# A change to a kernel

A Trainium2 kernel in raw Bass. Each change is traced through the code before it is run; then its result is given, and at the end why.

## The inputs

The reference program's inputs, by name, type and shape:

~~~text
x: float32 [16, 56, 128]
ctx_1024: float32 [16, 1500, 128]
mask_BxSxS2_ik1: int32 [16, 56, 1500]
g_xattn: float32 [2]
g_ffn: float32 [2]
L0_xattn_Wq: float32 [128, 128]
L0_xattn_bq: float32 [128]
L0_xattn_Wk: float32 [128, 128]
L0_xattn_bk: float32 [128]
L0_xattn_Wv: float32 [128, 128]
L0_xattn_bv: float32 [128]
L0_xattn_Wo: float32 [128, 128]
L0_xattn_bo: float32 [128]
L0_ffn_gate_w: float32 [128, 8]
L0_ffn_w1: float32 [8, 128, 512]
L0_ffn_b1: float32 [8, 512]
L0_ffn_w2: float32 [8, 512, 128]
L0_ffn_b2: float32 [8, 128]
L1_xattn_wq_kernel: float32 [128, 128]
L1_xattn_wq_bias: float32 [128]
L1_xattn_wk_kernel: float32 [128, 128]
L1_xattn_wk_bias: float32 [128]
L1_xattn_wv_kernel: float32 [128, 128]
L1_xattn_wv_bias: float32 [128]
L1_xattn_wo_kernel: float32 [128, 128]
L1_xattn_wo_bias: float32 [128]
L1_ffn_gate_W: float32 [128, 8]
L1_ffn_W1: float32 [8, 128, 64]
L1_ffn_b1: float32 [8, 64]
L1_ffn_W2: float32 [8, 64, 128]
L1_ffn_b2: float32 [8, 128]
L1_ffn_Ws1: float32 [128, 64]
L1_ffn_bs1: float32 [64]
L1_ffn_Ws2: float32 [64, 128]
L1_ffn_bs2: float32 [128]
L1_ffn_route_scale: float32 []
~~~

## The kernel

This version passes the check below. Parts that the changes do not touch are left out, as marked.

~~~python
from contextlib import ExitStack
import concourse.bass as bass
from concourse import mybir
ALU = mybir.AluOpType
ACT = mybir.ActivationFunctionType
AX = mybir.AxisListType
F32 = mybir.dt.float32
F16 = mybir.dt.float16
I32 = mybir.dt.int32
LAYERS = 2
B, S, D, S2 = 16, 56, 128, 1500
H = 16
HD = D // H
PAIRS = H // 2
PR = 2 * HD
G = B // 2
T = 2 * S
NB = LAYERS * B
KT, KP = 12, 125
CH, CW = 3, 500
KPC = CW // KP
KW = 128
VW = PR + 1
MASK0 = 3 * PR
SHIFT0 = MASK0 + S
ROWS = SHIFT0 + 2
SHIFT0_L0 = 3 * PR
ROWS_L0 = SHIFT0_L0 + 2
HALF = 64
HP = PAIRS // 2
SHW = CW // 2
# ... lines 32 to 36 left out
QK_SCALE = 4.0
EXP_SCALE = 1.0 / (QK_SCALE * QK_SCALE * float(HD) ** 0.5)
BIG = 32768.0
EPS = 1e-5
E0, F0C = 8, 4
E1, F1 = 8, 64
# ... lines 43 to 49 stand in the diff
    _at += _n
NCOLS = _at
BO, GX, GF, RS, NBC = 0, 2 * D, 2 * D + 2, 2 * D + 4, 2 * D + 5
# ... lines 53 to 58 left out
def has_q(s):
    return s % 2 == 1 and -1 <= s <= NB - 3
def has_a(s):
    return s % 2 == 1 and 3 <= s <= NB + 1
def has_f(s):
    return s % 2 == 0 and 4 <= s <= NB + 2
# ... lines 65 to 70 left out
def layer_of(n):
    return n // B
def tile_at(kt, lag):
    return (1, kt - lag) if kt >= lag else (2, kt - lag + KT)
def kv_uses(s):
    uses = []
# ... lines 77 to 88 stand in the diff
        uses += [(e - 2, f"h{e}", 1) for e in range(2, 8)]
    return uses
def fy_uses(s):
    uses = []
# ... lines 93 to 98 left out
    if has_a(s):
        uses += [(7, "y", 1), (9, "xT", 1), (10, "lg", 1)]
    if has_f(s):
        uses += [(7, "gT", 1)] + [(10, "y0", 0), (10, "y1", 1)]
    return sorted(uses, key=lambda u: u[0])
def issued_before(uses, s, kt):
# ... lines 105 to 113 stand in the diff
    return sum(u[2] if freed else 1 for t in range(-1, s) for u in uses(t))
def upto(uses, s, name, freed=False):
    n = before(uses, s, freed)
    for u in uses(s):
        n += u[2] if freed else 1
        if u[1] == name:
            return n
    raise KeyError((s, name))
def links(s):
    n = 0
# ... lines 124 to 130 stand in the diff
        n += 6 + 3 * (layer_of(s - 3) == 1)
    return n
def pool_links(s):
    n = 0
    if has_q(s):
# ... lines 136 to 143 left out
def opens_layer(n):
    return n in (B, B + 1)
# ... lines 146 to 152 stand in the diff
    def __init__(self, s):
        self.s = s
    def at(self, f):
        return f(self.s)
# ... lines 157 to 160 left out
def build(nc, x, ctxT, mask, wpack, bqrow, bcast, wo, bvc, w1_0, w2_0, b2_0, w1_1, w2_1, b2_1, ws2, bs1, out):
    with ExitStack() as ctx:
        def sb(name, shape, dt=F32):
            return ctx.enter_context(nc.sbuf_tensor(name, shape, dt))
        def ps(name, shape):
            return ctx.enter_context(nc.psum_tensor(name, shape, F32))
        def sem(name):
            return ctx.enter_context(nc.semaphore(name))
        W = sb("W", [128, NCOLS])
        def w(name):
            a, b = COLS[name]
            return W[:, a:b]
        bq_row = sb("bq_row", [1, LAYERS * D])
        bc = sb("bc", [128, NBC])
        gains = sb("gains", [128, 4])
        tbo = sb("tbo", [T, LAYERS, D])
        woE = sb("woE", [128, LAYERS, 2, D])
        bvE = sb("bvE", [128, LAYERS, 2])
# ... lines 179 to 192 left out
        X = sb("X", [T, G * D])
        C = sb("C", [128, S2])
        Chi = sb("Chi", [128, 2, S2], F16)
        Clo = sb("Clo", [128, 2, S2], F16)
        Whi = sb("Whi", [128, LAYERS, 2, D], F16)
        Wlo = sb("Wlo", [128, LAYERS, 2, D], F16)
# ... lines 199 to 201 left out
        kop = sb("kop", [128, 2, PAIRS, S2], F16)
        qmax = sb("qmax", [128, 2, PAIRS, 2, S], F16)
# ... lines 204 to 206 left out
        pick = sb("pick", [S, S], F16)
        shift_rows = sb("shift_rows", [2, SHW], F16)
        bkp = sb("bkp", [128, 2])
# ... lines 210 to 217 left out
        veq, rsq, rkq = sb("veq", [T, 1]), sb("rsq", [T, 1]), sb("rkq", [T, 1])
        vef, rsf = sb("vef", [T, 1]), sb("rsf", [T, 1])
# ... lines 220 to 227 stand in the diff
        ct = sb("ct", [2 * PAIRS, T], F16)
        OM = sb("OM", [128, 2, 2 * T])
        rden = sb("rden", [128, 2 * T])
        ON = sb("ON", [128, 2, 2, 2, S])
        XF = sb("XF", [T, D])
# ... lines 233 to 245 left out
        HR = sb("HR", [128, E0 * F0C, T])
        ysc = sb("ysc", [T, 2, 4, D])
        acc = sb("acc", [T, 2, D])
        pMX = ps("pMX", [128, 2, 512])
        pST = ps("pST", [128, 2, 512])
        pO = ps("pO", [128, 512])
# ... lines 252 to 264 stand in the diff
        init_w = sem("init_w")
        init_a = sem("init_a")
        init_dma = sem("init_dma")
        kop_in = [sem(f"kop_in{c}") for c in range(CH)]
        qmax_in = sem("qmax_in")
        qexp_in = [sem("qexp_in0"), sem("qexp_in1")]
        shift_in = sem("shift_in")
        mask_done, masksum_done, keep_done = sem("mask_done"), sem("masksum_done"), sem("keep_done")
        maskop_done = sem("maskop_done")
        khi_done, klo_done = sem("khi_done"), sem("klo_done")
        kv_ready, kv_free = sem("kv_ready"), sem("kv_free")
        mx_ready, max_done = sem("mx_ready"), sem("max_done")
        cc_ready = sem("cc_ready")
        st_ready, exp_done = sem("st_ready"), sem("exp_done")
        av_done, o_free = sem("av_done"), sem("o_free")
        fh_ready, fh_free = sem("fh_ready"), sem("fh_free")
        fy_ready, fy_free = sem("fy_ready"), sem("fy_free")
        statq_done, xnq_done = sem("statq_done"), sem("xnq_done")
        statf_done, xnf_done = sem("statf_done"), sem("xnf_done")
        on_done = sem("on_done")
        logit_done, gexp_done, gate_done = sem("logit_done"), sem("gexp_done"), sem("gate_done")
        ysum_done = sem("ysum_done")
        gelu_done = sem("gelu_done")
        x_done = sem("x_done")
        dve_link, pool_link = sem("dve_link"), sem("pool_link")
        stored = sem("stored")
        passed = sem("passed")
        block = ctx.enter_context(nc.Block())
        def apart(eng):
            eng.sem_inc(passed, 1)
# ... lines 295 to 334 stand in the diff
                    sp.dma_start(ws2b[:, :], ws2).then_inc(f_in, 16)
                    sp.dma_start(bs1b[:, :], bs1).then_inc(f_in, 16)
                    sp.dma_start(w1a[:, 0:E0 // 2, :], w1_0[0:E0 // 2].rearrange("e d f -> d e f")).then_inc(f_in, 16)
                    sp.dma_start(maskin[:, :], mask[0]).then_inc(mask_in, 16)
                if s == 2:
                    sp.dma_start(w1a[:, E0 // 2:, :], w1_0[E0 // 2:].rearrange("e d f -> d e f")).then_inc(f2_in, 16)
                    sp.dma_start(w1b[:, :, :], w1_1.rearrange("e d f -> d e f")).then_inc(f2_in, 16)
                    sp.dma_start(w2b[:, :, :], w2_1.rearrange("(c e) f d -> (e f) c d", e=2)).then_inc(f2_in, 16)
                if s == 3:
                    for half in (slice(0, E0 // 2), slice(E0 // 2, E0)):
                        sp.dma_start(w2a[:, half, :, :], w2_0[half].rearrange("e (c f) d -> f e c d", c=F0C)
                                     ).then_inc(f3_in, 16)
            def key_chunk(st, ahead, c):
                n, cols = st.s + ahead, slice(c * CW, (c + 1) * CW)
                dst = n % 2
                sp.wait_ge(klo_done, st.at(lambda s: CH * (s + ahead) + c + 1))
# ... lines 351 to 365 left out
                if n >= B:
                    half = S * (n % 2)
# ... lines 368 to 374 left out
            def step(st):
                s = st.s
                if has_m(s - 1):
                    sp.wait_ge(fy_free, st.at(lambda s: upto(fy_uses, s, "ct", True)))
                    apart(sp)
                    for h in range(2):
                        if layer_of(s - 1) == 0:
                            row = HALF * h + SHIFT0_L0
                            to = qexp[row:row + 2, (s - 1) % 2, 0:HP, :, :]
                        else:
                            to = qexp[SHIFT0:ROWS, (s - 1) % 2, HP * h:HP * (h + 1), :, :]
                        sp.dma_start(to.rearrange("r p j q -> r (p j q)"), ct[PAIRS * h:PAIRS * (h + 1), :]
                                     ).then_inc(shift_in, 16)
# ... lines 388 to 395 stand in the diff
                        sp.wait_ge(st_ready, st.at(lambda s: 2 * KT * (s - 1)))
                        apart(sp)
                    if layer_of(s) == 0:
                        for h in range(2):
                            rows = slice(HALF * h, HALF * h + SHIFT0_L0)
                            sp.dma_start(qexp[rows, s % 2, 0:HP, :, :], qmax[rows, s % 2, 0:HP, :, :]
                                         ).then_inc(qexp_in[s % 2], 16)
                    else:
                        sp.dma_start(qexp[0:SHIFT0, s % 2, :, :, :], qmax[0:SHIFT0, s % 2, :, :, :]
# ... lines 405 to 418 stand in the diff
                        sp.wait_ge(mx_ready, st.at(lambda s: NMAX * s))
# ... lines 420 to 441 stand in the diff
                    sp.dma_start(maskin[:, :], mask[(s + 3 - B) // 2]).then_inc(mask_in, 16)
                if has_k(s):
# ... lines 444 to 446 left out
            sp.wait_ge(x_done, 2 * G - 1)
            sp.dma_start(out[0:(G - 1) * T, :].rearrange("(g t) d -> t g d", g=G - 1),
                         X[:, 0:(G - 1) * D].rearrange("t (g d) -> t g d", g=G - 1)).then_inc(stored, 16)
            sp.wait_ge(x_done, 2 * G)
            sp.dma_start(out[(G - 1) * T:, :], X[:, (G - 1) * D:]).then_inc(stored, 16)
            sp.wait_ge(stored, 32)
        @block.gpsimd
        def _(pool):
            nc.gpsimd.memset(shift_rows[:, :], -1.0).then_inc(init_p, 1)
            pool.wait_ge(init_p, 1)
            nc.gpsimd.memset(shift_rows[0:1, :], -BIG).then_inc(init_p, 1)
            nc.gpsimd.memset(pick[:, :], 0.0).then_inc(init_p, 1)
            pool.wait_ge(init_p, 3)
            nc.gpsimd.affine_select(out=pick[:, :], in_=pick[:, :], compare_op=ALU.not_equal, fill=BIG,
                                    base=0, pattern=[[-1, S]], channel_multiplier=1).then_inc(init_p, 1)
            nc.gpsimd.memset(ident[:, :], 0.0).then_inc(init_p, 1)
            nc.gpsimd.memset(ident16[:, :], 0.0).then_inc(init_p, 1)
            nc.gpsimd.memset(sel[:, :], 0.0).then_inc(init_p, 1)
            nc.gpsimd.memset(mhalf[:, :], -0.5).then_inc(init_p, 1)
            nc.gpsimd.memset(keep[:, :], 1.0).then_inc(init_p, 1)
            pool.wait_ge(init_p, 9)
            for m in (ident, ident16):
                nc.gpsimd.affine_select(out=m[:, :], in_=m[:, :], compare_op=ALU.not_equal, fill=1.0,
                                        base=0, pattern=[[-1, 128]], channel_multiplier=1).then_inc(init_p, 1)
            nc.gpsimd.affine_select(out=sel[:, :].rearrange("p (g i) -> p g i", g=4),
                                    in_=sel[:, :].rearrange("p (g i) -> p g i", g=4),
                                    compare_op=ALU.not_equal, fill=1.0, base=-PR,
                                    pattern=[[-32, 4], [0, 32]], channel_multiplier=1).then_inc(init_p, 1)
            def links_before(s):
                return sum(pool_links(t) for t in range(-1, s))
            def low_part(st, c):
                if not has_k(st.s):
                    return
                cols = slice(c * CW, (c + 1) * CW)
                pool.wait_ge(kv_free, st.at(lambda s: upto(kv_uses, s, f"k{c}", True)))
# ... lines 482 to 485 left out
                nc.gpsimd.tensor_copy(khi[:, cols], kfull[:, c, :]).then_inc(khi_done, 1)
                pool.wait_ge(khi_done, st.at(lambda s: CH * (s + 1) + c + 1))
                nc.gpsimd.tensor_tensor(klo[:, cols], kfull[:, c, :], khi[:, cols], ALU.subtract).then_inc(klo_done, 1)
            def mask_part(st, c):
                if has_q(st.s) and st.s + 1 >= B:
                    cols = slice(c * CW, (c + 1) * CW)
# ... lines 492 to 494 left out
            def step(st):
                s = st.s
                linked = [0]
                def link(ins):
                    linked[0] += 1
                    ins.then_inc(pool_link, 1)
                    pool.wait_ge(pool_link, links_before(s) + linked[0])
# ... lines 502 to 533 left out
                if has_a(s):
# ... lines 535 to 541 left out
                    nc.gpsimd.tensor_scalar(xnf[:, :], XF[:, :], mvf[:, 0:1], rsf[:, :],
                                            ALU.subtract, ALU.mult).then_inc(xnf_done, 1)
                if has_end(s):
                    pool.wait_ge(fy_free, upto(fy_uses, s - 1, "y1", True))
                    apart(pool)
                    y0, y1 = ysc[:, 0, 0:2, :], ysc[:, 1, 0:2, :]
                    link(nc.gpsimd.tensor_tensor(y0, y0, ysc[:, 0, 2:4, :], ALU.add))
                    pool.wait_ge(fy_free, upto(fy_uses, s, "y3", True))
# ... lines 550 to 553 left out
                if has_mask(s):
                    pool.wait_ge(mask_in, 16 * (maskraw_count(s) + 1))
                    apart(pool)
                    nc.gpsimd.tensor_scalar(maskraw[:, :], maskin[:, :], 0, -BIG, ALU.is_equal, ALU.mult
                                            ).then_inc(mask_done, 1)
                assert linked[0] == pool_links(s), (s, linked[0], pool_links(s))
                if s <= NB - 3:
# ... lines 561 to 567 stand in the diff
                            apart(pool)
                        nc.gpsimd.tensor_copy(Chi[:, s % 2, cols], C[:, cols]).then_inc(chi_done, 1)
                        pool.wait_ge(chi_done, st.at(lambda s: CH * (s + 1) + c + 1))
                        nc.gpsimd.tensor_tensor(Clo[:, s % 2, cols], C[:, cols], Chi[:, s % 2, cols], ALU.subtract
                                                ).then_inc(ctx_split, 1)
# ... lines 573 to 585 stand in the diff
                    return
                slot = tile % RING
# ... lines 588 to 592 left out
            def step(st):
                s = st.s
                def evacuate(kt):
                    for use in [u[1] for u in kv_uses(s) if u[0] == kt]:
                        c = int(use[1])
                        act.wait_ge(kv_ready, st.at(lambda s: upto(kv_uses, s, use)))
# ... lines 599 to 604 stand in the diff
                            if s >= 2:
                                act.wait_ge(av_done, st.at(lambda s: KT * (s - 1)))
                            nc.scalar.activation(
                                V[0:KP, s % 2, 4 * c:4 * c + 4, :, 0:PR].rearrange("k t p i -> k (t p) i"),
                                pKV[0:KP, :].rearrange("k (m i) -> k m i", i=PR), ACT.Copy).then_inc(kv_free, 1)
                for kt in range(KT):
# ... lines 611 to 616 stand in the diff
                    exps(st, kt, 1)
                    if side_by_side and not (has_f(s) and kt == 10):
                        evacuate(kt)
                    if kt == 0 and has_q(s) and s + 1 >= B:
# ... lines 621 to 623 left out
                    if kt == 11 and has_a(s):
                        act.wait_ge(logit_done, st.at(lambda s: a_count(s) + 1))
                        if layer_of(s - 2) == 0:
                            nc.scalar.activation(ge[:, :], lg[:, :], ACT.Exp, bias=lneg[:, :], scale=1.0
                                                 ).then_inc(gexp_done, 1)
                        else:
                            nc.scalar.activation(ge[:, :], lg[:, :], ACT.Exp, scale=-1.0).then_inc(gexp_done, 1)
# ... lines 631 to 677 stand in the diff
                ig = ident[:, :].rearrange("p (g i) -> p g i", g=4)
                for k, (a, b) in enumerate(((0, HD), (HD, PR), (PR, PR + 1))):
                    nc.vector.tensor_reduce(rowmask[:, k:k + 1], ig[:, :, a:b], AX.XY, ALU.add).then_inc(init_l, 1)
                dve.wait_ge(init_l, 5)
                dve.wait_ge(wo_in, 16 * 8)
                dve.wait_ge(init_a, 1)
                for j in range(2):
                    for l in range(LAYERS):
                        for r in range(2):
                            nc.vector.tensor_scalar(bvm[:, l, r, j, :], ones[:, 0:S], rowmask[:, j:j + 1],
                                                    bvE[:, l, r:r + 1], ALU.mult, ALU.mult).then_inc(init_l, 1)
                    nc.vector.tensor_scalar(headmask[:, :, j, :], ones[:, :].rearrange("p (r q) -> p r q", r=2),
                                            rowmask[:, j:j + 1], rowmask[:, 2:3], ALU.mult, ALU.add).then_inc(init_l, 1)
                for l in range(LAYERS):
                    nc.vector.tensor_scalar(tbo[:, l, :], bc[0:T, BO + l * D:BO + (l + 1) * D], gains[0:T, l:l + 1], None,
                                            ALU.mult).then_inc(init_l, 1)
# ... lines 694 to 696 left out
            def step(st):
                s = st.s
                linked = [0]
                def link(ins, alone=False):
                    linked[0] += 1
                    k = linked[0]
                    ins.then_inc(dve_link, 1)
                    dve.wait_ge(dve_link, st.at(lambda s: links_before(s) + k))
                    if alone:
                        apart(dve)
# ... lines 707 to 710 left out
                def hidden(back, use):
                    e, t = int(use[1]), s - back
                    ready(fh_ready, fh_uses, back, use)
                    if layer_of(t - 2 if has_a(t) else t - 3) == 0:
                        nc.vector.tensor_tensor(
                            HR[:, F0C * e:F0C * (e + 1), :], pFH[:, 0:F0C * T].rearrange("p (c t) -> p c t", c=F0C),
                            w("b1_0")[:, F0C * e:F0C * (e + 1)].unsqueeze(2).broadcast_to([128, F0C, T]),
                            ALU.add).then_inc(fh_free, 1)
                    elif e == 0:
                        nc.vector.tensor_tensor(
                            HR[:, 0:4, :], pFH[:, 0:4 * T].rearrange("p (c t) -> p c t", c=4),
                            w("b1_1").unsqueeze(2).broadcast_to([128, 4, T]), ALU.add).then_inc(fh_free, 1)
                    else:
                        nc.vector.tensor_scalar(HR[0:F1, 4, :], pFH[0:F1, 0:T], bs1b[:, 0:1], None, ALU.add
                                                ).then_inc(fh_free, 1)
                def from_fh(back, use):
                    if use == "qT":
                        ready(fh_ready, fh_uses, back, use)
                        nc.vector.tensor_copy(xnqT[:, :], pFH[:, 0:T]).then_inc(fh_free, 1)
                        nc.vector.tensor_copy(keepT[:, :], pFH[0:1, 128:128 + T]).then_inc(fh_free, 1)
                    elif use == "q":
# ... lines 732 to 739 stand in the diff
                    ready(fy_ready, fy_uses, back, use)
                    l = layer_of(s - back - 2)
                    if use == "ct":
                        if s > 1:
                            dve.wait_ge(shift_in, 32 * (s - 1))
                        nc.vector.tensor_copy(ct[:, :], pFY[0:2 * PAIRS, 0:T // 2].bitcast(F16)).then_inc(fy_free, 1)
# ... lines 746 to 749 left out
                    elif use == "y":
                        if s >= 5:
                            dve.wait_ge(xnf_done, a_count(s))
                            dve.wait_ge(fy_ready, upto(fy_uses, s - 2, "xT"))
# ... lines 754 to 806 left out
                for kt in range(KT):
# ... lines 808 to 839 left out
                    if has_end(s) and kt == 11:
                        dve.wait_ge(ysum_done, end_count(s) + 1)
                        dve.wait_ge(fy_free, upto(fy_uses, s, "yb", True))
                        g = 2 + layer_of(s - 4)
                        nc.vector.scalar_tensor_tensor(out=xg((s - 5) // 2), in0=acc[:, 1, :],
                                                       scalar=gains[0:T, g:g + 1], in1=acc[:, 0, :],
                                                       op0=ALU.mult, op1=ALU.add).then_inc(x_done, 1)
                    if has_q(s) and kt == 1:
                        if s + 1 >= B:
# ... lines 849 to 856 stand in the diff
                                                ).then_inc(keep_done, 1)
                assert linked[0] == links(s), (s, linked[0], links(s))
# ... lines 859 to 869 stand in the diff
            def score_half(st, kt, h):
                back, tile = tile_at(kt, E_LAG)
# ... lines 872 to 879 left out
                for i in range(HP):
                    if layer_of(n) == 0:
                        rows, slot = slice(HALF * h, HALF * h + ROWS_L0), i
                    else:
                        rows, slot = slice(0, ROWS), HP * h + i
# ... lines 885 to 908 left out
            def max_scores(st, m):
                n, b = st.s, st.s % 2
                c, i = divmod(m, PAIRS)
                if m == 0:
                    pe.wait_ge(qmax_in, q_total(n))
# ... lines 914 to 917 left out
                if layer_of(n) == 0:
                    h = 1 - m % 2
                    rows, slot = slice(HALF * h, HALF * h + SHIFT0_L0), i // 2
                else:
                    rows, slot = slice(0, SHIFT0), i
                nc.tensor.matmul(pMX[0:T, m % 2, 0:CW], qmax[rows, b, slot, :, :].rearrange("r j q -> r (j q)"),
# ... lines 924 to 929 stand in the diff
                if s == 4:
                    pe.wait_ge(f2_in, 16 * 3)
                def free(sem_, uses, name):
                    first = before(uses, s) == 0 and uses(s)[0][1] == name
                    if not first:
                        def n(s):
                            u = [x for x in uses(s) if x[1] == name][0]
                            return upto(uses, s, name, True) - u[2]
                        pe.wait_ge(sem_, st.at(n))
                def project(kt):
                    for use in [u[1] for u in kv_uses(s) if u[0] == kt]:
                        c = int(use[1])
# ... lines 942 to 948 stand in the diff
                            for i, (m, x_) in enumerate(((Whi, Chi), (Whi, Clo), (Wlo, Chi))):
                                mm = nc.tensor.matmul(pKV[:, 0:CW], m[:, l, 0, :], x_[:, b, cols],
                                                      start=(i == 0), stop=(i == 2))
                        else:
                            l = layer_of(s)
                            for i in range(KPC):
                                first = (KPC * c + i) * KP
                                rows = min(KW, S2 - first)
                                cols = slice(first, first + rows)
# ... lines 958 to 963 left out
                def small(use):
# ... lines 965 to 981 left out
                    elif use == "gT":
                        pe.wait_ge(gate_done, st.at(lambda s: f_count(s) + 1))
                        mm = nc.tensor.transpose(pFY[0:NE + 1, 0:T], gate[:, :], ident[0:T, 0:T])
                    elif use == "ct":
                        pe.wait_ge(cc_ready, st.at(lambda s: s))
                        mm = nc.tensor.transpose(pFY[0:2 * PAIRS, 0:T // 2].bitcast(F16),
                                                 cc[:, :, :, :].rearrange("t h i p -> t (h i p)"), ident16[0:T, 0:T])
                    elif use == "yb":
                        l = layer_of(s - 4)
                        if l == 1:
# ... lines 992 to 1008 stand in the diff
                                    mm = nc.tensor.matmul(o, HR[:, F0C * e + c, :], w2a[:, e, c, :],
                                                          start=(c == 0), stop=(c == F0C - 1))
                            else:
                                half = slice(F1 * (e % 2), F1 * (e % 2 + 1))
                                mm = nc.tensor.matmul(o, HR[half, e // 2, :], w2b[half, e // 2, :],
                                                      start=True, stop=True)
                    mm.then_inc(fy_ready, 1)
                for kt in range(KT):
# ... lines 1017 to 1021 left out
                    if experts:
                        if has_m(s):
# ... lines 1024 to 1032 stand in the diff
                    elif together:
                        for h in range(2):
# ... lines 1035 to 1051 left out
                    for use in [u[1] for u in fh_uses(s) if u[0] == kt]:
                        free(fh_free, fh_uses, use)
                        if use == "qT":
                            pe.wait_ge(xnq_done, st.at(lambda s: q_count(s) + 1))
                            nc.tensor.transpose(pFH[:, 0:T], xnq[:, :], ident[0:T, 0:T])
                            nc.tensor.transpose(pFH[0:1, 128:128 + T], keep[:, :], ident[0:T, 0:T]).then_inc(fh_ready, 1)
                        elif use == "q":
                            l = layer_of(s + 1)
# ... lines 1060 to 1065 stand in the diff
                        else:
                            e = int(use[1:])
                            l = layer_of(s - 2 if s % 2 else s - 3)
# ... lines 1069 to 1082 left out
def kernel(**inputs):
# ... lines 1084 to 1092 left out
    wk = [arr("L0_xattn_Wk").T, arr("L1_xattn_wk_kernel")]
    wv = [arr("L0_xattn_Wv").T, arr("L1_xattn_wv_kernel")]
# ... lines 1095 to 1125 left out
~~~

## The check

Each version is built for the chip and then run in the instruction-level simulator with its race detector on. The run must end, and the outputs must be finite and agree with the reference within bounds. A version can fail by a data race, a semaphore race, a deadlock, NaN or inf, wrong values, a read of memory that it has not written, or a refusal by the build. The simulator fills memory that was never written with NaN and refuses most reads of bytes that still belong to an earlier tile.

## Change 1, to the kernel above

~~~diff
--- before.py
+++ after.py
@@ -43,7 +43,7 @@
 NE = 8
 COLS = {}
 _at = 0
-for _name, _n in (("wq0", D), ("wq1", D), ("wk0", D), ("wv0", D), ("wk1", D), ("wv1", D),
+for _name, _n in (("wk0", D), ("wq0", D), ("wq1", D), ("wv0", D), ("wk1", D), ("wv1", D),
                   ("bk0", 1), ("bk1", 1), ("gate0", NE), ("gate1", NE), ("b1_0", E0 * F0C),
                   ("b1_1", E1 * F1 // 128), ("ws1", F1)):
     COLS[_name] = (_at, _at + _n)
@@ -77,12 +77,13 @@
     if has_k(s):
         uses += [(2, "k0", 1), (4, "k1", 1), (6, "k2", 1)]
     if has_v(s):
-        uses += [(8, "v0", 1), (9, "v1", 1), (10, "v2", 1)]
+        first = 7 if has_f(s) else 8
+        uses += [(first, "v0", 1), (first + 1, "v1", 1), (10, "v2", 1)]
     return uses
 def fh_uses(s):
     uses = []
     if has_q(s):
-        uses += [(4, "qT", 2), (5 if s < 0 else 6, "q", 1)]
+        uses += [(2, "qT", 2), (3, "q", 2)] if s < 0 else [(4, "qT", 2), (6, "q", 2)]
     if has_a(s):
         uses += [(10, "h0", 1), (11, "h1", 1)]
     if has_f(s) and layer_of(s - 3) == 0:
@@ -105,9 +106,13 @@
     if kt > 0:
         return [(0, u[1]) for u in uses(s) if u[0] == kt - 1]
     return [(1, u[1]) for u in uses(s - 1) if u[0] == KT - 1]
-def experts_of(i):
+def experts_of(l, i):
+    if l == 0:
+        return 2 * i, 2 * i + 1
     e = 4 * (i // 2) + i % 2
     return e, e + 2
+def gelu_parts(s):
+    return 0 if not has_f(s) else 4 if layer_of(s - 3) == 0 else 2
 def columns_of(e):
     return slice(D * (e % 4), D * (e % 4 + 1))
 def before(uses, s, freed=False):
@@ -124,7 +129,7 @@
     if has_m(s - 1):
         n += 2
     if has_q(s):
-        n += 2
+        n += 3
     if has_a(s):
         n += 2 + (layer_of(s - 2) == 0)
     if has_f(s):
@@ -146,7 +151,7 @@
 def b_total(n, c):
     return sum(96 if layer_of(t) == 0 else 80 if opens_layer(t) and c == CH - 1 else 64 for t in range(n + 1))
 def q_total(n):
-    return sum(192 if layer_of(t) == 0 else 112 if opens_layer(t) else 96 for t in range(n + 1))
+    return sum(96 if layer_of(t) == 0 else 64 if opens_layer(t) else 48 for t in range(n + 1))
 def qexp_total(n):
     return sum(32 if layer_of(t) == 0 else 16 for t in range(n % 2, n + 1, 2))
 class Step:
@@ -220,8 +225,9 @@
         xnq = sb("xnq", [T, D])
         xnqT = sb("xnqT", [128, T])
         keepT = sb("keepT", [1, T])
-        qhi = sb("qhi", [128, T], F16)
-        qlo = sb("qlo", [128, T], F16)
+        qhi = sb("qhi", [128, 2, 2, S], F16)
+        qlo = sb("qlo", [128, 2, 2, S], F16)
+        head_of = sb("head_of", [128, LAYERS, 2])
         mx = sb("mx", [T, 2, CH, PAIRS])
         m8 = sb("m8", [T, PAIRS])
         cc = sb("cc", [T, 2, 2, HP], F16)
@@ -252,13 +258,17 @@
         pKV = ps("pKV", [128, 512])
         pFH = ps("pFH", [128, 512])
         pFY = ps("pFY", [128, 512])
+        wk_in, bias_in, bc_in = sem("wk_in"), sem("bias_in"), sem("bc_in")
+        x0_in, c0_in = sem("x0_in"), [sem(f"c0_in{c}") for c in range(CH)]
         w_in, x_in, f_in, f2_in, f3_in, wo_in = sem("w_in"), sem("x_in"), sem("f_in"), sem("f2_in"), sem("f3_in"), sem("wo_in")
         c_in = sem("c_in")
         init_c = sem("init_c")
         init_chi = sem("init_chi")
+        init_k, init_b, init_clo = sem("init_k"), sem("init_b"), sem("init_clo")
         chi_done = sem("chi_done")
         ctx_split = sem("ctx_split")
         mask_in = sem("mask_in")
+        init_h = sem("init_h")
         init_p = sem("init_p")
         init_v = sem("init_v")
         init_l = sem("init_l")
@@ -295,40 +305,34 @@
         def groups(f):
             return lambda s: sum(f(t) for t in range(-1, s))
         q_count, a_count, f_count, end_count = groups(has_q), groups(has_a), groups(has_f), groups(has_end)
+        gelu_count = groups(gelu_parts)
         mask_count = groups(lambda t: has_q(t) and t + 1 >= B)
         def xg(g):
             return X[:, D * (g % G):D * (g % G + 1)]
         maskraw_count = groups(has_mask)
+        def queries(eng, n):
+            for row, part in ((0, qhi), (PR, qhi), (2 * PR, qlo)):
+                if layer_of(n) == 0:
+                    for h in range(2):
+                        at = HALF * h + row
+                        eng.dma_start(qmax[at:at + PR, n % 2, 0:HP, :, :],
+                                      part[HALF * h:HALF * (h + 1), n % 2, :, :]).then_inc(qmax_in, 16)
+                else:
+                    eng.dma_start(qmax[row:row + PR, n % 2, :, :, :], part[:, n % 2, :, :]).then_inc(qmax_in, 16)
+            if opens_layer(n):
+                eng.dma_start(qmax[MASK0:SHIFT0, n % 2, :, :, :].rearrange("s p j q -> s (p j) q"),
+                              pick[:, :].unsqueeze(1).broadcast_to([S, H, S])).then_inc(qmax_in, 16)
         @block.sync
         def _(sp):
-            sp.dma_start(W[:, :], wpack).then_inc(w_in, 16)
-            sp.dma_start(bq_row[:, D:], bqrow[:, D:]).then_inc(w_in, 16)
-            for h in range(2):
-                sp.dma_start(bq_row[:, HALF * h:HALF * (h + 1)].rearrange("o (r p) -> o r p", r=PR),
-                             bqrow[:, 0:D].rearrange("o (r h p) -> h o r p", r=PR, h=2)[h]).then_inc(w_in, 16)
-            sp.dma_start(bc[:, :], bcast.partition_broadcast(128)).then_inc(w_in, 16)
-            a = COLS["bk0"][0]
-            for h in range(2):
-                sp.dma_start(bkp[HALF * h:HALF * (h + 1), :],
-                             wpack[:, a:a + 2].rearrange("(r h p) c -> h r p c", r=PR, h=2)[h]).then_inc(w_in, 16)
-            sp.dma_start(C[:, :], ctxT[0]).then_inc(c_in, 16)
-            sp.dma_start(X[:, :].rearrange("t (g d) -> t g d", g=G),
-                         x.rearrange("(g t) d -> t g d", g=G)).then_inc(x_in, 16)
-            sp.wait_ge(init_p, 2)
-            for b in range(2):
-                for h in range(2):
-                    row = HALF * h + SHIFT0_L0
-                    sp.dma_start(kop[row:row + 2, b, 0:HP, :].rearrange("r p (i n) -> r (p i) n", n=SHW),
-                                 shift_rows[:, :].unsqueeze(1).broadcast_to([2, HP * S2 // SHW, SHW])
-                                 ).then_inc(init_dma, 16)
+            sp.dma_start(W[:, 0:D], wpack[:, 0:D]).then_inc(wk_in, 16)
+            sp.dma_start(xg(0), x[0:T, :]).then_inc(x0_in, 16)
+            for c in range(CH):
+                sp.dma_start(C[:, c * CW:(c + 1) * CW], ctxT[0, :, c * CW:(c + 1) * CW]).then_inc(c0_in[c], 16)
+            sp.dma_start(W[:, D:], wpack[:, D:]).then_inc(w_in, 16)
+            sp.dma_start(X[:, D:].rearrange("t (g d) -> t g d", g=G - 1),
+                         x[T:, :].rearrange("(g t) d -> t g d", g=G - 1)).then_inc(x_in, 16)
+            sp.dma_start(bc[:, :], bcast.partition_broadcast(128)).then_inc(bc_in, 16)
             def late_loads(s):
-                if s == 0:
-                    sp.wait_ge(init_w, 4)
-                    for g in range(4):
-                        rows = slice(32 * g, 32 * g + PR)
-                        sp.dma_start(woE[rows, :, :, :], wo.rearrange("l (r g i) n -> g i l r n", r=2, g=4)[g]
-                                     ).then_inc(wo_in, 16)
-                        sp.dma_start(bvE[rows, :, :], bvc.rearrange("l g i r -> g i l r")[g]).then_inc(wo_in, 16)
                 if s == 1:
                     sp.dma_start(b2x[0:NE, 0, :], b2_0).then_inc(f_in, 16)
                     sp.dma_start(b2x[:, 1, :], b2_1).then_inc(f_in, 16)
@@ -388,8 +392,6 @@
                 if has_k(s - 1):
                     key_chunk(st, 0, 2)
                 if has_m(s):
-                    if s == 0:
-                        sp.wait_ge(init_dma, 64)
                     sp.wait_ge(qmax_in, q_total(s))
                     apart(sp)
                     if is_batch(s - 2):
@@ -405,14 +407,14 @@
                                      ).then_inc(qexp_in[s % 2], 16)
                 if s <= NB - 3:
                     if s == -1:
-                        sp.wait_ge(init_c, 4 * LAYERS + CH)
+                        sp.wait_ge(init_clo, CH)
                     else:
                         sp.wait_ge(ctx_split, st.at(lambda s: CH * (s + 1)))
                     apart(sp)
                     sp.dma_start(C[:, :], ctxT[(s + 2) % B]).then_inc(c_in, 16)
                 if has_k(s):
                     key_chunk(st, 1, 0)
-                    if has_q(s):
+                    if has_q(s) and s >= 0:
                         sp.wait_ge(fh_free, st.at(lambda s: upto(fh_uses, s, "q", True)))
                         apart(sp)
                     if s >= 1:
@@ -420,22 +422,8 @@
                         apart(sp)
                         sp.wait_ge(qexp_in[(s - 1) % 2], qexp_total(s - 1))
                         apart(sp)
-                    if s == -1:
-                        sp.wait_ge(init_v, 1)
-                    half = S * ((s + 1) % 2)
-                    for row, part in ((0, qhi), (PR, qhi), (2 * PR, qlo)):
-                        for j in range(2):
-                            if s + 1 < B:
-                                for h in range(2):
-                                    at, of = HALF * h + row + HD * j, HALF * h + HALF // 2 * j
-                                    sp.dma_start(qmax[at:at + HD, (s + 1) % 2, 0:HP, j, :],
-                                                 part[of:of + HALF // 2, half:half + S]).then_inc(qmax_in, 16)
-                            else:
-                                sp.dma_start(qmax[row + HD * j:row + HD * (j + 1), (s + 1) % 2, :, j, :],
-                                             part[64 * j:64 * (j + 1), half:half + S]).then_inc(qmax_in, 16)
-                    if opens_layer(s + 1):
-                        sp.dma_start(qmax[MASK0:SHIFT0, (s + 1) % 2, :, :, :].rearrange("s p j q -> s (p j) q"),
-                                     pick[:, :].unsqueeze(1).broadcast_to([S, H, S])).then_inc(qmax_in, 16)
+                    if s >= 0:
+                        queries(sp, s + 1)
                 if s >= B - 1 and has_mask(s + 1):
                     sp.wait_ge(masksum_done, st.at(lambda s: mask_count(s) + 1))
                     apart(sp)
@@ -561,7 +549,7 @@
                     for c in range(CH):
                         cols = slice(c * CW, (c + 1) * CW)
                         if c == 0:
-                            pool.wait_ge(c_in, st.at(lambda s: 16 * (s + 3)))
+                            pool.wait_ge(c_in, st.at(lambda s: 16 * (s + 2)))
                             apart(pool)
                         if s >= 0:
                             pool.wait_ge(kv_ready, st.at(lambda s: upto(kv_uses, s, f"v{c}")))
@@ -573,13 +561,39 @@
             run_steps(step)
         @block.scalar
         def _(act):
-            act.wait_ge(c_in, 16)
+            at = COLS["bk0"][0]
+            for h in range(2):
+                act.dma_start(bkp[HALF * h:HALF * (h + 1), :],
+                              wpack[:, at:at + 2].rearrange("(r h p) c -> h r p c", r=PR, h=2)[h]).then_inc(bias_in, 16)
+            for h in range(2):
+                act.dma_start(bq_row[:, HALF * h:HALF * (h + 1)].rearrange("o (r p) -> o r p", r=PR),
+                              bqrow[:, 0:D].rearrange("o (r h p) -> h o r p", r=PR, h=2)[h]).then_inc(bias_in, 16)
+            act.dma_start(bq_row[:, D:], bqrow[:, D:]).then_inc(bias_in, 16)
             for c in range(CH):
                 cols = slice(c * CW, (c + 1) * CW)
+                act.wait_ge(c0_in[c], 16)
                 nc.scalar.activation(Chi[:, 0, cols], C[:, cols], ACT.Copy).then_inc(init_chi, 1)
-            act.wait_ge(w_in, 112)
-            nc.scalar.activation(gains[:, :], bc[:, GX:GX + 4], ACT.Tanh).then_inc(init_a, 1)
-            act.wait_ge(init_v, 7)
+            def early_loads(s, kt):
+                if s == -1 and kt == 5:
+                    act.wait_ge(fh_free, upto(fh_uses, s, "q", True))
+                    queries(act, 0)
+                if s == 0 and kt == 0:
+                    act.wait_ge(init_p, 2)
+                    for b in range(2):
+                        for h in range(2):
+                            row = HALF * h + SHIFT0_L0
+                            act.dma_start(kop[row:row + 2, b, 0:HP, :].rearrange("r p (i n) -> r (p i) n", n=SHW),
+                                          shift_rows[:, :].unsqueeze(1).broadcast_to([2, HP * S2 // SHW, SHW])
+                                          ).then_inc(init_dma, 16)
+                if s == 0 and kt == 11:
+                    act.wait_ge(init_w, 4)
+                    for g in range(4):
+                        rows = slice(32 * g, 32 * g + PR)
+                        act.dma_start(woE[rows, :, :, :], wo.rearrange("l (r g i) n -> g i l r n", r=2, g=4)[g]
+                                      ).then_inc(wo_in, 16)
+                        act.dma_start(bvE[rows, :, :], bvc.rearrange("l g i r -> g i l r")[g]).then_inc(wo_in, 16)
+                    act.wait_ge(bc_in, 16)
+                    nc.scalar.activation(gains[:, :], bc[:, GX:GX + 4], ACT.Tanh).then_inc(init_a, 1)
             def exps(st, kt, h):
                 back, tile = tile_at(kt, E_LAG)
                 if not is_batch(st.s - back):
@@ -599,6 +613,8 @@
                         if use[0] == "k":
                             if s >= 0:
                                 act.wait_ge(klo_done, st.at(lambda s: CH * s + c + 1))
+                            else:
+                                act.wait_ge(init_b, 1)
                             nc.scalar.activation(kfull[:, c, :], pKV[:, 0:CW], ACT.Identity,
                                                  bias=bkp[:, 0:1] if s + 1 < B else w("bk1"), scale=1.0).then_inc(kv_free, 1)
                         else:
@@ -611,6 +627,7 @@
                     side_by_side = has_m(s) and layer_of(s) == 0
                     if has_f(s) and kt == 10:
                         evacuate(kt)
+                    early_loads(s, kt)
                     exps(st, kt, 0)
                     if not side_by_side and not (has_f(s) and kt == 10):
                         evacuate(kt)
@@ -631,47 +648,65 @@
                     if kt == 9 and has_f(s):
                         act.wait_ge(fh_free, st.at(lambda s: before(fh_uses, s + 1, True)))
                         if layer_of(s - 3) == 0:
-                            for half in (HR[:, 0:E0 * F0C // 2, :], HR[:, E0 * F0C // 2:, :]):
-                                nc.scalar.activation(half, half, ACT.Gelu).then_inc(gelu_done, 1)
+                            for part in range(4):
+                                two = HR[:, 2 * F0C * part:2 * F0C * (part + 1), :]
+                                nc.scalar.activation(two, two, ACT.Gelu).then_inc(gelu_done, 1)
                         else:
                             nc.scalar.activation(HR[:, 0:4, :], HR[:, 0:4, :], ACT.Gelu).then_inc(gelu_done, 1)
                             nc.scalar.activation(HR[0:F1, 4, :], HR[0:F1, 4, :], ACT.Gelu).then_inc(gelu_done, 1)
             run_steps(step)
         @block.vector
         def _(dve):
-            nc.vector.memset(qmax[:, :, :, :, :].rearrange("p b r j q -> p (b r j q)"), 0.0).then_inc(init_v, 1)
             Vf = V[:, :, :, :, :].rearrange("k b t p i -> k (b t p) i")
             nc.vector.memset(Vf[:, :, PR:PR + 1], 1.0).then_inc(init_v, 1)
             nc.vector.memset(pO[:, :], 0.0).then_inc(init_w, 1)
             nc.vector.memset(woE[:, :, :, :], 0.0).then_inc(init_w, 1)
             nc.vector.memset(bvE[:, :, :], 0.0).then_inc(init_w, 1)
             nc.vector.memset(b2x[:, 0, :], 0.0).then_inc(init_w, 1)
-            dve.wait_ge(w_in, 112)
-            for name, width in (("wq0", 2 * D), ("wk0", D), ("wk1", D), ("bk1", 1)):
+            nc.vector.memset(head_of[:, :, :], 0.0).then_inc(init_h, 1)
+            dve.wait_ge(init_h, 1)
+            for k in range(4):
+                quarter = slice(32 * k, 32 * (k + 1))
+                nc.vector.memset(head_of[quarter, 0, k % 2:k % 2 + 1], 1.0).then_inc(init_h, 1)
+            for j in range(2):
+                nc.vector.memset(head_of[64 * j:64 * (j + 1), 1, j:j + 1], 1.0).then_inc(init_h, 1)
+            def scaled(name, width):
                 a = COLS[name][0]
-                nc.vector.tensor_scalar(W[:, a:a + width], W[:, a:a + width], QK_SCALE, None, ALU.mult).then_inc(init_v, 1)
-            nc.vector.tensor_scalar(bkp[:, :], bkp[:, :], QK_SCALE, None, ALU.mult).then_inc(init_v, 1)
-            nc.vector.tensor_scalar(bq_row[:, :], bq_row[:, :], QK_SCALE, None, ALU.mult).then_inc(init_v, 1)
-            dve.wait_ge(init_v, 6)
-            for l in range(LAYERS):
-                for m in range(2):
-                    a = COLS[("wk", "wv")[m] + str(l)][0]
-                    kv, hi, lo = W[:, a:a + D], Whi[:, l, m, :], Wlo[:, l, m, :]
-                    if l == 0 and m == 0:
-                        kv = kv.rearrange("d (r h p) -> d h r p", r=PR, h=2)
-                        hi, lo = (x_.rearrange("d (h r p) -> d h r p", r=PR, h=2) for x_ in (hi, lo))
-                    nc.vector.tensor_copy(hi, kv).then_inc(init_c, 1)
-                    dve.wait_ge(init_c, 4 * l + 2 * m + 1)
-                    nc.vector.tensor_tensor(lo, kv, hi, ALU.subtract).then_inc(init_c, 1)
-            dve.wait_ge(init_c, 2)
-            nc.vector.tensor_copy(w("wk0").rearrange("d (h r p) -> d h r p", r=PR, h=2),
-                                  w("wq0").rearrange("d (r h p) -> d h r p", r=PR, h=2)).then_inc(init_v, 1)
-            for c in range(CH):
+                return nc.vector.tensor_scalar(W[:, a:a + width], W[:, a:a + width], QK_SCALE, None, ALU.mult)
+            def split_weights(l, m, done, n):
+                a = COLS[("wk", "wv")[m] + str(l)][0]
+                kv, hi, lo = W[:, a:a + D], Whi[:, l, m, :], Wlo[:, l, m, :]
+                if l == 0 and m == 0:
+                    kv = kv.rearrange("d (r h p) -> d h r p", r=PR, h=2)
+                    hi, lo = (x_.rearrange("d (h r p) -> d h r p", r=PR, h=2) for x_ in (hi, lo))
+                nc.vector.tensor_copy(hi, kv).then_inc(done, 1)
+                dve.wait_ge(done, n + 1)
+                nc.vector.tensor_tensor(lo, kv, hi, ALU.subtract).then_inc(done, 1)
+            dve.wait_ge(wk_in, 16)
+            scaled("wk0", D).then_inc(init_v, 1)
+            dve.wait_ge(init_v, 2)
+            split_weights(0, 0, init_k, 0)
+            def low_context(c):
                 cols = slice(c * CW, (c + 1) * CW)
                 dve.wait_ge(init_chi, c + 1)
-                nc.vector.tensor_tensor(Clo[:, 0, cols], C[:, cols], Chi[:, 0, cols], ALU.subtract).then_inc(init_c, 1)
-            dve.wait_ge(init_p, 12)
-            dve.wait_ge(x_in, 16)
+                nc.vector.tensor_tensor(Clo[:, 0, cols], C[:, cols], Chi[:, 0, cols], ALU.subtract).then_inc(init_clo, 1)
+            def query_weights():
+                dve.wait_ge(bias_in, 16 * 5)
+                nc.vector.tensor_scalar(bkp[:, :], bkp[:, :], QK_SCALE, None, ALU.mult).then_inc(init_b, 1)
+                nc.vector.tensor_scalar(bq_row[:, :], bq_row[:, :], QK_SCALE, None, ALU.mult).then_inc(init_b, 1)
+                dve.wait_ge(w_in, 16)
+                scaled("wq0", 2 * D).then_inc(init_v, 1)
+                dve.wait_ge(init_v, 3)
+                dve.wait_ge(init_k, 2)
+                nc.vector.tensor_copy(w("wk0").rearrange("d (h r p) -> d h r p", r=PR, h=2),
+                                      w("wq0").rearrange("d (r h p) -> d h r p", r=PR, h=2)).then_inc(init_b, 1)
+            def other_weights():
+                scaled("wk1", D).then_inc(init_v, 1)
+                scaled("bk1", 1).then_inc(init_v, 1)
+                split_weights(0, 1, init_c, 0)
+                dve.wait_ge(init_v, 5)
+                for m in range(2):
+                    split_weights(1, m, init_c, 2 + 2 * m)
             def late_constants():
                 nc.vector.memset(ones[:, :], 1.0).then_inc(init_l, 1)
                 nc.vector.memset(gate[:, NE:NE + 1], 1.0).then_inc(init_l, 1)
@@ -732,8 +767,16 @@
                         ready(fh_ready, fh_uses, back, use)
                         if s > 0:
                             dve.wait_ge(qmax_in, q_total(s))
-                        link(nc.vector.tensor_copy(qhi[:, :], pFH[:, 0:T]))
-                        nc.vector.tensor_tensor(qlo[:, :], pFH[:, 0:T], qhi[:, :], ALU.subtract).then_inc(fh_free, 1)
+                        if s == -1:
+                            dve.wait_ge(init_h, 7)
+                        q = pFH[:, 0:T].rearrange("p (b q) -> p b q", b=2)
+                        own = head_of[:, layer_of(s + 1), :]
+                        for j in range(2):
+                            link(nc.vector.tensor_scalar(qhi[:, :, j, :], q, own[:, j:j + 1], None, ALU.mult))
+                        for j in range(2):
+                            nc.vector.scalar_tensor_tensor(out=qlo[:, :, j, :], in0=q, scalar=own[:, j:j + 1],
+                                                           in1=qhi[:, :, j, :], op0=ALU.mult, op1=ALU.subtract
+                                                           ).then_inc(fh_free, 1)
                     else:
                         hidden(back, use)
                 def from_fy(back, use):
@@ -849,8 +892,20 @@
                             dve.wait_ge(x_done, st.at(lambda s: (s + 1 - B) // 2 + 1))
                         if s >= 1:
                             dve.wait_ge(xnq_done, q_count(s))
+                        if s == -1:
+                            dve.wait_ge(x0_in, 16)
+                        if s == 1:
+                            dve.wait_ge(x_in, 16)
                         link(nc.vector.bn_stats(stq[:, :], xg((s + 1) // 2)), alone=True)
                         nc.vector.bn_aggr(mvq[:, :], stq[:, :]).then_inc(statq_done, 1)
+                    if s == -1 and kt == 1:
+                        low_context(0)
+                        query_weights()
+                        low_context(1)
+                    if s == -1 and kt == 2:
+                        low_context(2)
+                    if s == -1 and kt == 5:
+                        other_weights()
                     if has_q(s) and s + 1 >= B and kt == 2:
                         dve.wait_ge(masksum_done, st.at(lambda s: mask_count(s) + 1))
                         nc.vector.tensor_scalar(keep[:, :], masksum[:, :], -BIG * (S2 - 0.5), None, ALU.is_gt
@@ -859,11 +914,12 @@
             run_steps(step)
         @block.tensor
         def _(pe):
-            pe.wait_ge(init_v, 9)
             pe.wait_ge(init_p, 12)
             def keys_of(tile):
                 return slice(tile * KP, min(tile * KP + KW, S2))
             def score_operands(n, tile):
+                if n == 0 and tile == 0:
+                    pe.wait_ge(init_dma, 64)
                 if tile == 0:
                     pe.wait_ge(qexp_in[n % 2], qexp_total(n))
                     pe.wait_ge(shift_in, 32 * (n + 1))
@@ -924,6 +980,9 @@
                                  kop[rows, b, slot, c * CW:(c + 1) * CW], start=True, stop=True).then_inc(mx_ready, 1)
             def step(st):
                 s = st.s
+                if s == 0:
+                    pe.wait_ge(init_v, 5)
+                    pe.wait_ge(init_c, 6)
                 if s == 3:
                     pe.wait_ge(init_l, 17)
                     pe.wait_ge(f_in, 16 * 5)
@@ -942,7 +1001,8 @@
                         free(kv_free, kv_uses, use)
                         if use[0] == "k":
                             if s == -1:
-                                pe.wait_ge(init_c, 4 * LAYERS + c + 1)
+                                pe.wait_ge(init_k, 2)
+                                pe.wait_ge(init_clo, c + 1)
                             else:
                                 pe.wait_ge(ctx_split, st.at(lambda s: CH * s + c + 1))
                             b, l, cols = (s + 1) % 2, layer_of(s + 1), slice(c * CW, (c + 1) * CW)
@@ -992,17 +1052,17 @@
                             nc.tensor.matmul(pFY[0:T, 0:D], HR[0:F1, 4, :], ws2b[:, :], start=True, stop=False)
                         mm = nc.tensor.matmul(pFY[0:T, 0:D], gateT[:, :], b2x[:, l, :], start=(l == 0), stop=True)
                     else:
-                        if use == "y0":
-                            if s == 4:
-                                pe.wait_ge(f3_in, 32)
-                            pe.wait_ge(gelu_done, st.at(lambda s: 2 * f_count(s) + 1))
+                        if use == "y0" and s == 4:
+                            pe.wait_ge(f3_in, 32)
+                        if use == "y0" or use == "y1" and layer_of(s - 3) == 0:
+                            pe.wait_ge(gelu_done, gelu_count(s) + 1 + int(use[1]))
                         if use == "y2":
-                            pe.wait_ge(gelu_done, 2 * f_count(s))
+                            pe.wait_ge(gelu_done, gelu_count(s))
                         l = layer_of(s - 4 if s % 2 else s - 3)
                         i = int(use[1])
                         if l == 1 and i % 2:
                             pe.wait_ge(fy_ready, upto(fy_uses, s, f"y{i - 1}"))
-                        for e in experts_of(i):
+                        for e in experts_of(l, i):
                             o = pFY[0:T, columns_of(e)]
                             if l == 0:
                                 for c in range(F0C):
@@ -1024,9 +1084,9 @@
                             max_scores(st, m0)
                         weigh(st, kt)
                         project(kt)
-                        small("y0")
                         if has_m(s):
                             max_scores(st, m0 + 1)
+                        small("y0")
                         small("y1")
                         score_half(st, kt, 0)
                         score_half(st, kt, 1)
@@ -1060,6 +1120,8 @@
                             wq, bq = w(f"wq{l}"), bq_row[:, l * D:(l + 1) * D]
                             if l == 0:
                                 wq = w("wk0")
+                            if s == -1:
+                                pe.wait_ge(init_b, 3)
                             nc.tensor.matmul(pFH[:, 0:T], wq, xnqT[:, :], start=True, stop=False)
                             nc.tensor.matmul(pFH[:, 0:T], bq, keepT[:, :],
                                              start=False, stop=True).then_inc(fh_ready, 1)
~~~

### Trace

**1. The hunks, in order.**
- COLS puts wk0 at W columns 0:128, wq0 128:256, wq1 256:384.
- kv_uses moves v0/v1 to kt 7/8 on has_f steps; fh_uses gives q two frees and puts qT/q at kt 2/3 for s=-1.
- experts_of takes a layer, gelu_parts is new, links gains one, and q_total is halved.
- qhi/qlo become [128,2,2,S], head_of is added, and there are new semaphores.
- queries() holds the qmax DMAs. Start-up loads are split between SP and ACT, and several SP waits go.
- C, X, W, bc and c_in thresholds change.
- ACT gains early_loads, init_b and four Gelu parts.
- DVE loses the qmax memset and splits its weight set-up.
- PE waits are redistributed, y0 moves behind max_scores, and the gelu_done counts change.

**2. Is qmax read where nothing writes, now that its memset is gone?** Layer 0 writes rows 0:48 and 64:112, pairs 0:4, both j. Its readers take `HALF * h + SHIFT0_L0` with SHIFT0_L0=48 and slots 0..3, which is exactly that. Layer 1 writes rows 0:48 over all pairs, and `opens_layer` fills 48:104 for n=16 and n=17, one per buffer. Every row read has a writer.

**3. Are the zeros still in the right places?** In layer 0, partition 64h+4r+p has j=r//8, so quarter 2h+j belongs to j. `head_of[quarter, 0, k % 2:k % 2 + 1]` says the same. In layer 1, partition 8r+p gives j=partition//64, as the second loop does. qhi is f16(q·own) and qlo is q·own−qhi, both 0 for the foreign head. Source [64,2,56] and destination [16,4,2,56] walk (r,p,j,q) alike, 7168 elements each. The scalar_tensor_tensor has one PSUM tensor and one SBUF tensor, and the Trainium skill limits a VectorE instruction to one PSUM tensor input.

**4. Counts around q.** Links: one bn_stats and two qhi writes make 3, as `n += 3` says. The two qlo writes give fh_free 2, matching `(3, "q", 2)`. q_total(0)=6·16=96; layer 1 gives 3·16=48, or 64 on opening. head_of: 1+4+2=7, as waited.

**5. SP skips the q wait at s=-1. Does queries(sp,1) at s=0 race with qlo?** has_q(0) is false, so no direct wait stands there. Earlier in step 0, `sp.wait_ge(qmax_in, q_total(s))` needs 96, which only ACT's six DMAs supply, and ACT issued them after fh_free reached 4. The chain orders it. It also separates SP's increments from ACT's on qmax_in.

**6. Start-up by hand, s=-1.**
- ACT: c0_in[c] → Chi → init_chi. DVE: wk_in, init_v 1 (V ones) then 2 (wk0), and init_k 2.
- DVE kt 1: x0_in, statistics, clo 0, bias_in 80 (2+2+1 DMAs), w_in, init_v 3, wk0 overwritten after init_k 2, init_b 3, clo 1. At kt 2: clo 2.
- PE kt 2: k0 on init_k 2 and init_clo 1, then qT. DVE kt 3 frees 2. PE kt 3: q on init_b 3 and fh_free 2. DVE kt 4 frees 2 more; ACT kt 5 sees 4.
- ACT's k0 evacuation at kt 2 waits init_b 1, which is the bkp scaling.
- DVE kt 5: init_v 5, init_c 6; PE takes both at s=0.

No printed wait points backwards. Whether Pool makes xnq before its second low_part, which needs k1 at kt 4, lies in left-out lines.

**7. C and X.** SP's reload of C waits init_clo 3, after both ACT and DVE read it. It is now the first c_in increment, so 16·(s+2)=16 at s=-1 is right. X columns 0:D come under x0_in; the rest under x_in, taken by DVE at s=1 before xg(1). Pool reads behind statq_done.

**8. SP drops init_w. Can the b2x load at s=1 meet the memset of b2x?** late_loads is absent from the printed part of step, whose only gap is lines 444 to 446 at its end, so it follows `key_chunk(st, 1, 0)`. That waits klo_done 7, which waits kv_free for k0 of step 1, made by ACT after its s=0 kt 11 `act.wait_ge(init_w, 4)`. Ordered.

**9. SP and DVE drop init_p; init_dma moves.** DVE gets ident through fh_ready, since PE begins with init_p 12; SP's pick at n=16 comes through fh_free. The kop shift rows 48:50 and 112:114 are disjoint from the key rows, and max_scores reads only 48 rows. The score of batch 0, tile 0 waits init_dma 64, four DMAs. Layer 1 rewrites come behind st_ready.

**10. wo, gains.** Eight DMAs give wo_in 128; bc_in precedes Tanh, and init_a carries it to DVE. The call site of late_constants is left out, so its position against ACT's kt 11 cannot be checked.

**11. Experts.** In layer 0, y0 uses 0,1; y1 uses 2,3; y2 4,5; y3 6,7. Part p of the Gelu covers HR chunks 8p:8p+8, experts 2p and 2p+1. The waits are +1 and +2 for y0 and y1; y2 takes the full count one step later. y0 frees 0 and y1 frees 1, so the pair shares one evacuation, and columns 0..3 hold experts 0..3 as before. Layer 1 keeps old pairs, two parts, and its fy_ready wait between row tiles. A second `start` clears bits, not the finished columns' data, according to the Trainium skill.

**12. v0 at kt 7.** Uses stay sorted: 6,7,8,10. Could ACT, waiting av_done KT·(s-1) at kt 7, block PE? PE weighs at kt 8 before projecting v1 there. The lag is left out. Moving max_scores ahead of y0 only delays the expert wait.

**13. Host packing.** wpack must follow COLS; its assembly is left out, so nothing printed shows a mismatch.

**14. Weighing.** No printed line yields a fault. The remaining risks are hidden orders: Pool at s=-1, the weigh lag, the late_constants place and the packing. The riskiest new access is SP reading qhi for n=1, closed by `sp.wait_ge(qmax_in, q_total(s))`. The expectation is a pass; if it fails, a deadlock at start-up is likeliest.

Verdict before the run: it passes the check (chance of passing: 77 in 100).

### Result

The version passed the check. It also gave the right result on a Trainium2 chip.

## Why change 1 passed

A near version failed with a data race:

~~~text
RaceCondition: Serialization hazard (Pool instruction with Q7 core 0 writing SBUF partitions 32-47 then Pool instruction with Q7 core 2 writing SBUF partitions 32-47): the earlier instruction is Pool instruction #17 and engine Pool is only synchronized with Pool instructions through #15 when the current instruction issues; two Q7 cores both reading, or both writing, the same 16 SBUF partitions at the same time can corrupt data and hang the Pool engine (seen on trn2 hardware). Make the Pool engine wait for the earlier instruction's completion before it issues the current one.
Earlier instruction:
[cut]
~~~

From that version to this one:

~~~diff
--- before.py
+++ after.py
@@ -269,4 +269,5 @@
         ctx_split = sem("ctx_split")
         mask_in = sem("mask_in")
+        init_h = sem("init_h")
         init_p = sem("init_p")
         init_v = sem("init_v")
@@ -452,11 +453,5 @@
             nc.gpsimd.memset(mhalf[:, :], -0.5).then_inc(init_p, 1)
             nc.gpsimd.memset(keep[:, :], 1.0).then_inc(init_p, 1)
-            nc.gpsimd.memset(head_of[:, :, :], 0.0).then_inc(init_p, 1)
-            pool.wait_ge(init_p, 10)
-            for k in range(4):
-                quarter = slice(32 * k, 32 * (k + 1))
-                nc.gpsimd.memset(head_of[quarter, 0, k % 2:k % 2 + 1], 1.0).then_inc(init_p, 1)
-            for j in range(2):
-                nc.gpsimd.memset(head_of[64 * j:64 * (j + 1), 1, j:j + 1], 1.0).then_inc(init_p, 1)
+            pool.wait_ge(init_p, 9)
             for m in (ident, ident16):
                 nc.gpsimd.affine_select(out=m[:, :], in_=m[:, :], compare_op=ALU.not_equal, fill=1.0,
@@ -669,4 +664,11 @@
             nc.vector.memset(bvE[:, :, :], 0.0).then_inc(init_w, 1)
             nc.vector.memset(b2x[:, 0, :], 0.0).then_inc(init_w, 1)
+            nc.vector.memset(head_of[:, :, :], 0.0).then_inc(init_h, 1)
+            dve.wait_ge(init_h, 1)
+            for k in range(4):
+                quarter = slice(32 * k, 32 * (k + 1))
+                nc.vector.memset(head_of[quarter, 0, k % 2:k % 2 + 1], 1.0).then_inc(init_h, 1)
+            for j in range(2):
+                nc.vector.memset(head_of[64 * j:64 * (j + 1), 1, j:j + 1], 1.0).then_inc(init_h, 1)
             def scaled(name, width):
                 a = COLS[name][0]
@@ -767,5 +769,5 @@
                             dve.wait_ge(qmax_in, q_total(s))
                         if s == -1:
-                            dve.wait_ge(init_p, 19)
+                            dve.wait_ge(init_h, 7)
                         q = pFH[:, 0:T].rearrange("p (b q) -> p b q", b=2)
                         own = head_of[:, layer_of(s + 1), :]
@@ -913,5 +915,5 @@
         @block.tensor
         def _(pe):
-            pe.wait_ge(init_p, 19)
+            pe.wait_ge(init_p, 12)
             def keys_of(tile):
                 return slice(tile * KP, min(tile * KP + KW, S2))
~~~

The easiest place to break it was filling `head_of`. One memset zeroes it all; six more set ones over 32 or 64 partitions. Here they run on VectorE: `dve.wait_ge(init_h, 1)` orders the zeros first, the six then write disjoint bytes, and `dve.wait_ge(init_h, 7)` (1+4+2) precedes the first read.

In the near version Pool issued the six with no wait between them after `pool.wait_ge(init_p, 10)`. Q7 cores count from the operand's start partition. For k=1, `head_of[quarter, 0, ...]` starts at 32, so core 0 writes 32-47. For j=0, `head_of[64 * j:64 * (j + 1), 1, ...]` starts at 0, so core 2 writes 32-47. That is likely the named pair: only the k=1 memset puts core 0 there, and the j=0 memset is the next that puts core 2 there. The two columns differ, yet the message's rule concerns the same 16 partitions, not the same bytes. The skill's GPSIMD page adds that consecutive Pool instructions are no barrier between cores.

Pool's remaining set-up tiles all start at partition 0, so each core keeps its own partitions, and `pool.wait_ge(init_p, 9)` matches the nine increments before it.

The trace in hindsight. The forecast was right. Step 4 decided the `head_of` count, 7, and step 3 its contents; neither asked why the engine writing it matters, which is what the near version's failure turned on. One false step: 9, "max_scores reads only 48 rows". That holds in layer 0; in layer 1 it reads `slice(0, SHIFT0)`, 104 rows. The shift rows at issue are layer 0's, so the conclusion stands. Step 1's "q_total is halved" is also inexact: the layer-opening term goes from 112 to 64, as step 4 has it. Steps 6, 10, 12 and 13 left doubts on unprinted lines (Pool's order at s=-1, the `late_constants` call, the weigh lag, the packing); the pass settles them for this version. Step 7's "Pool reads behind statq_done" also rests on left-out lines.

To carry over. When new constants are filled by Pool memsets with different start partitions, map each write's Q7 cores from its own start and look for a completion wait wherever two cores meet the same 16 partitions, even in different columns.
